# A change to a kernel

A Trainium2 kernel in raw Bass. Each change is traced through the code before it is run; then its result is given, and at the end why.

## The inputs

From the reference program:

~~~python
kernel_name = 'mk_lm_tower_d1_tok_ids1024_r4_4f51e9'
~~~

The reference program's inputs, by name, type and shape:

~~~text
x: int32 [8, 256]
L0_tok_level_emb: float32 [32, 256]
L0_attn_Wq: float32 [256, 256]
L0_attn_bq: float32 [256]
L0_attn_Wk: float32 [256, 256]
L0_attn_bk: float32 [256]
L0_attn_Wv: float32 [256, 256]
L0_attn_bv: float32 [256]
L0_attn_Wo: float32 [256, 256]
L0_attn_bo: float32 [256]
L0_attn_Er: float32 [512, 16]
L0_ffn_norm1_w: float32 [256]
L0_ffn_norm2_w: float32 [256]
L0_ffn_wq: float32 [256, 256]
L0_ffn_wk: float32 [256, 256]
L0_ffn_wv: float32 [256, 256]
L0_ffn_wo: float32 [256, 256]
L0_ffn_router_w: float32 [256, 8]
L0_ffn_sh_gate: float32 [256, 512]
L0_ffn_sh_up: float32 [256, 512]
L0_ffn_sh_down: float32 [512, 256]
L0_ffn_e_gate: float32 [8, 256, 512]
L0_ffn_e_up: float32 [8, 256, 512]
L0_ffn_e_down: float32 [8, 512, 256]
~~~

## The kernel

This version passes the check below. Parts that the changes do not touch are left out, as marked.

~~~python
import concourse.bass as bass
from concourse import mybir
from contextlib import ExitStack
F32 = mybir.dt.float32
F32R = mybir.dt.float32r
BF16 = mybir.dt.bfloat16
I32 = mybir.dt.int32
U32 = mybir.dt.uint32
ALU = mybir.AluOpType
ACT = mybir.ActivationFunctionType
AX = mybir.AxisListType
B, S, D = 8, 256, 256
T = B * S
H, DK = 16, 16
L = 32
E, F = 8, 512
P = 128
NT = T // P
DC = D // P
FC = F // P
# ... lines 21 to 29 left out
NG = H // HG
BP = 4
NQUAD = B // BP
QI = 8
# ... lines 34 to 41 left out
SLOTS_X = (2 * T + E * (P - 1)) // P
# ... lines 43 to 50 left out
class Chain:
    def __init__(self, eng, sem):
        self.eng, self.sem, self.base, self.k, self.trip, self.per = eng, sem, 0, 0, None, 0
# ... lines 54 to 58 left out
    def __call__(self, ins, apart=None):
        ins.then_inc(self.sem, 1)
        self.k += 1
        done = self.base + self.k
        self.eng.wait_ge(self.sem, done if self.trip is None else self.trip * self.per + done)
        if apart is not None:
            self.eng.sem_inc(apart)
def build_program(nc, a, outs):
    ctx = ExitStack()
    with ctx:
        def sem(name):
            return ctx.enter_context(nc.semaphore(name))
# ... lines 71 to 73 left out
        g.sem = sem
        g.ps = ctx.enter_context(nc.psum_tensor("ps", [P, 8, 512], F32))
        g.identF = kept("identF", [P, P], F32)
        g.identB = kept("identB", [P, P], BF16)
        g.negIB = kept("negIB", [P, P], BF16)
        g.xs = nc.dram_tensor("expert_in", [SLOTS_X * P, DX], F32, kind="Internal").ap()
# ... lines 80 to 86 stand in the diff
        g.LG = kept("LG", [P, NT, E], F32)
        g.s_sw, g.s_zd = sem("shared_w"), sem("zeroed")
        g.s_ld = [sem("fa_load" + n) for n in names(LOADS)]
        g.s_w = sem("ex_w")
        g.s_st = [sem("pj_stored" + n) for n in names(2)]
        def kept_right(name, shape):
            return ctx.enter_context(nc.sbuf_tensor(name, shape, F32, side="right"))
        with ExitStack() as mid:
            g.OT = mid.enter_context(nc.sbuf_tensor("OT", [P, NT, NG, P], F32))
            with ExitStack() as upper:
# ... lines 97 to 113 left out
                g.WG = kept_right("WG", [P, E, DC, F])
                full_attention(nc, g, a)
            g.WU, g.WD = kept_right("WU", [P, E, DC, F]), kept_right("WD", [P, E, FC, D])
            g.SG, g.SU, g.SD = kept_right("SG", [P, DC, F]), kept_right("SU", [P, DC, F]), kept_right("SD", [P, FC, D])
# ... lines 118 to 129 left out
def tables(nc, g, a):
    sem, ps = g.sem, g.ps
    s_in = [sem("in_" + n) for n in ("tok", "tab", "w", "er", "id", "wo", "bias", "dump", "const")]
    s_ohb, s_ohx = ([sem("tab_" + n + k) for k in names(2)] for n in ("codes", "onehot"))
    s_dve, s_pool = sem("tab_dve"), sem("tab_pool")
    s_lv, s_lvp, s_oh, s_sq, s_ln, s_keep, s_proj, s_sp, s_turn, s_qkTc, s_ac, s_made, s_idb, s_rs = (
        sem("tab_" + n) for n in "levels levelsB onehot3 square norm kept proj split turned qkTc ac made idb rstd".split())
    with ExitStack() as c:
# ... lines 138 to 140 left out
        acc, Dl, nD, rD, zer = (sb(n, [B, S], F32) for n in ("acc", "Dl", "nD", "rD", "zer"))
# ... lines 142 to 148 left out
        W = sb("W", [P, 3, DC, D], F32)
# ... lines 150 to 168 left out
        with nc.Block() as block:
# ... lines 170 to 184 left out
            def _(act):
                for n, w in enumerate((a["WqT"], a["WkT"], a["WvT"])):
# ... lines 187 to 190 left out
                copy = lambda out, in_: nc.scalar.activation(out, in_, ACT.Copy)
# ... lines 192 to 214 left out
            def _(pool):
# ... lines 216 to 234 left out
                do(G.tensor_tensor(rr[:], emb[:], bo[:], ALU.add))
# ... lines 236 to 239 left out
            def _(dve):
                do = Chain(dve, s_dve)
                V = nc.vector
                do(V.memset(zer[:], 0.0))
                dve.wait_ge(s_in[1], 16)
                do(V.tensor_scalar(emb[:], emb[:], EMB_SCALE, None, ALU.mult))
                do(V.bn_stats(st[:], emb[:]))
                do(V.bn_aggr(mv[:, 0:2], st[:]))
                V.tensor_scalar(mv[:, 2:3], mv[:, 1:2], LN_EPS, None, ALU.add).then_inc(s_ln, 1)
                dve.wait_ge(s_in[4], 16)
                V.tensor_copy(g.identB[:], g.identF[:]).then_inc(s_idb, 1)
                V.tensor_scalar(g.negIB[:], g.identF[:], -1.0, None, ALU.mult).then_inc(s_idb, 1)
                dve.wait_ge(s_rs, 1)
                V.tensor_scalar(xt[:], emb[:], mv[:, 0:1], mv[:, 3:4], ALU.subtract, ALU.mult).then_inc(s_ln, 1)
                dve.wait_ge(s_in[0], 16)
                do(V.tensor_copy(tokf[:], tok[:]))
                do(V.tensor_scalar(acc[:], tokf[:], 41.0, None, ALU.is_equal))
                for close in (93.0, 125.0):
                    do(V.scalar_tensor_tensor(acc[:], tokf[:], close, acc[:], ALU.is_equal, ALU.add))
                do(V.scalar_tensor_tensor(acc[:], tokf[:], 40.0, acc[:], ALU.is_equal, ALU.subtract))
                for opened in (91.0, 123.0):
                    do(V.scalar_tensor_tensor(acc[:], tokf[:], opened, acc[:], ALU.is_equal, ALU.add))
                do(V.tensor_tensor_scan(Dl[:], acc[:], zer[:], 0.0, ALU.add, ALU.add))
                do(V.tensor_scalar(nD[:], Dl[:], -1.0, None, ALU.mult))
                do(V.tensor_scalar(rD[:], Dl[:], -1.0, float(L - 1), ALU.mult, ALU.add))
                do(V.tensor_tensor_scan(acc[:], nD[:], rD[:], 0.0, ALU.max, ALU.min))
                V.tensor_tensor(lev[:], acc[:], Dl[:], ALU.add).then_inc(s_lv, 1)
                dve.wait_ge(s_lv, 1)
                dve.wait_ge(s_in[8], 80)
                V.scalar_tensor_tensor(lev4[:], lev[:].unsqueeze(2).to_broadcast([B, S, HG]), float(HG), h4[:].unsqueeze(1).to_broadcast([B, S, HG]),
                                       ALU.mult, ALU.add).then_inc(s_lv, 1)
                dve.wait_ge(s_in[6], 48)
                for n in range(2):
                    dve.wait_ge(s_proj, n + 2)
                    do(V.tensor_tensor(tab[:, n].rearrange("p g d -> p (g d)"), ps[:, 5 + n, 0:NG * DK], bias[:, n].rearrange("p g d -> p (g d)"), ALU.add))
                split(V, do, tab[:], r1[:], r2[:], [x[:] for x in parts])
                for n in range(SLOTS):
                    at = slice(n * DK, (n + 1) * DK)
                    do(V.tensor_copy(g.QT[:, :, at], parts[LEFT[n]][:, 0]))
                    do(V.tensor_copy(KT[:, :, at], parts[RIGHT[n]][:, 1]))
                dve.wait_ge(s_proj, 4)
                dve.wait_ge(s_rs, 2)
                V.tensor_tensor(g.VT[:, :, 0:DK], ps[:, 7, 0:D].rearrange("p (h d) -> p h d", h=H), biasV[:].rearrange("p (h d) -> p h d", h=H),
                                ALU.add).then_inc(s_sp, 1)
# ... lines 284 to 300 left out
            def _(pe):
                mm = nc.tensor.matmul
# ... lines 303 to 309 left out
                for n in range(2):
                    for k in range(HG):
                        for c_ in range(DC):
                            last = mm(ps[k * L:(k + 1) * L, 5 + n, 0:NG * DK], xT[:, c_], W[:, n, c_, k * NG * DK:(k + 1) * NG * DK],
# ... lines 314 to 369 left out
def level_attention(nc, g):
    sem, ps = g.sem, g.ps
    (s_evac, s_mx, s_tr, s_m, s_qp, s_qb, s_ap, s_ab, s_w, s_ws, s_pv, s_ot) = (
        sem("la_" + n) for n in "evac halfmax turned max q_made q_kept a_made a_kept sums sums_kept out out_kept".split())
    s_built, s_ready, s_exp = ([sem("la_" + n + k) for k in names(2)] for n in ("built", "ready", "exp"))
    s_end = [sem("la_end" + k) for k in names(2)]
    s_ones = sem("la_ones")
    NS = S // QI
    N = NQUAD * NS
    CHUNKS = N // STEPS
    HALF = P // QI
# ... lines 381 to 387 left out
    with ExitStack() as c:
# ... lines 389 to 402 left out
        with nc.Block() as block:
# ... lines 404 to 409 left out
            LATE = NQUAD * 2 - 1
# ... lines 411 to 416 left out
            def _(pe):
                mm = nc.tensor.matmul
                def make_unit(u):
# ... lines 420 to 430 left out
                    mm(ps[0:KP, banks[0]], g.QT[:, grp], rhs, start=True, stop=True).then_inc(s_qp, 1)
                    if need > 0:
                        pe.wait_ge(s_ab, need)
                    mm(ps[0:L3, banks[1]], g.ACP[:, grp], rhs, start=True, stop=True).then_inc(s_ap, 1)
                def build(n, jh):
# ... lines 436 to 443 left out
                    at = slice(k * QI, (k + 1) * QI)
# ... lines 445 to 457 left out
                def subtract_max(n):
                    pe.wait_ge(s_m, n + 1)
# ... lines 460 to 464 left out
                def sum_levels(y, jh):
# ... lines 466 to 473 left out
                    if jh and st == PAIRS - 1:
                        last.then_inc(s_w, 1)
# ... lines 476 to 488 left out
                def weigh_late(b):
                    if b == 0:
                        pe.wait_ge(s_ws, (LATE + 1) * PER)
# ... lines 492 to 525 left out
            def _(act):
                def keep_unit(u):
# ... lines 528 to 530 left out
                    nc.scalar.activation(AQ[:, ch % 2, grp].rearrange("p b i h -> p (b i h)"), ps[0:L3, bank], ACT.Copy).then_inc(s_ab, 1)
                def copy_half(n):
                    act.wait_ge(s_built[0], n + 1)
                    nc.scalar.activation(SA[:, n % 2], ps[:, 2 * (n % 2)], ACT.Copy).then_inc(s_evac, 1)
                def keep_out(r, x):
# ... lines 536 to 538 left out
                    nc.scalar.activation(g.OT[:, t, 2 * gp:2 * gp + 2], OUT.rearrange("p (g i) -> p g i", g=2), ACT.Copy).then_inc(s_ot, 1)
# ... lines 540 to 552 left out
                for b in (1, 3):
                    act.wait_ge(s_end[1], b // 2 + 1)
                    t = ((LATE // 2) * BP + b) * 2 + LATE % 2
                    nc.scalar.activation(g.OT[:, t], ps[:, b].rearrange("p (g i) -> p g i", g=NG), ACT.Copy).then_inc(s_ot, 1)
            @block.vector
            def _(dve):
# ... lines 559 to 567 left out
                def keep_sums(ch):
                    r, part = divmod(ch, PER)
                    dve.wait_ge(s_w, ch + 1)
# ... lines 571 to 575 left out
                for n in range(N):
                    dve.wait_ge(s_tr, n + 1)
                    nc.vector.reduce_max(m[:, n % 2], XT.rearrange("p (q j) -> p q j", q=4), AX.X).then_inc(s_m, 1)
# ... lines 579 to 589 left out
GT = 2
GN = NT // GT
GC = GT * P
def pe_turn_rows(nc, pe, g, s, i):
    if not first(i):
        pe.wait_ge(s.at, i)
# ... lines 596 to 599 left out
def pe_turn_att(nc, pe, g, s, i):
    pe.wait_ge(s.at, i + 1)
# ... lines 602 to 607 left out
def act_keep_att(nc, act, g, s, i, s_h):
# ... lines 609 to 611 left out
    nc.scalar.activation(s.ATT[:], g.ps[:, 2].rearrange("p (c t) -> p c t", c=DC), ACT.Copy).then_inc(s.attc, 1)
def dve_divide_heads(nc, dve, g, s, i):
    dve.wait_ge(s.rows, i + 1)
    if not first(i):
        dve.wait_ge(s.at, i)
# ... lines 617 to 621 left out
    nc.vector.tensor_tensor(s.AT[:].rearrange("p k (h d) -> p (k h) d", d=DK), rows[:, :, 0:DK],
                            s.rec[:].unsqueeze(2).to_broadcast([P, GT * H, DK]), ALU.mult).then_inc(s.at, 1)
def head_buffers(g, c, nc, tag, n=1):
# ... lines 625 to 628 left out
    s.rows, s.recip, s.at, s.att, s.attc = (g.sem(tag + n) for n in ("rows", "recip", "at", "att", "attc"))
    return s
def project(nc, g, a):
    sem, ps = g.sem, g.ps
    (s_h, s_hs, s_var, s_rs, s_x, s_ms, s_r2, s_hn, s_ht, s_htc, s_moved, s_v, s_vk, s_dv, s_half, s_apart) = (
        sem("pj_" + n) for n in "h hs var rs x ms r2 hn ht htc moved v vkept dve half apart".split())
    s_q, s_hi, s_r1, s_mi, s_lo = ([sem("pj_" + n + k) for k in "qk"] for n in ("made_", "high_", "rest_", "mid_", "low_"))
    s_st = g.s_st
    with ExitStack() as c:
# ... lines 638 to 643 left out
        W = sb("W", [P, 3, DC, D], F32)
# ... lines 645 to 647 left out
        with nc.Block() as block:
# ... lines 649 to 684 left out
            def _(pe):
                mm = nc.tensor.matmul
# ... lines 687 to 702 left out
                def query_key(i, n):
                    pe.wait_ge(s_htc, i + 1)
# ... lines 705 to 744 left out
            def _(act):
                def copy(out, in_):
                    return nc.scalar.activation(out, in_, ACT.Copy)
                def residual(i):
                    act.wait_ge(s_h, i + 1)
                    copy(g.HS[:, bass.ds(i * GT, GT)], ps[:, 3].rearrange("p (k d) -> p k d", d=D)).then_inc(s_hs, 1)
                def turned(i):
                    act.wait_ge(s_ht, i + 1)
                    copy(hT[:], ps[:, 4].rearrange("p (c t) -> p c t", c=DC)).then_inc(s_htc, 1)
# ... lines 754 to 761 left out
                def value(i):
                    act.wait_ge(s_v, i + 1)
                    copy(g.V2[:, bass.ds(i * GT, GT)], ps[:, 7].rearrange("p (k h d) -> p k h d", h=H, d=DK)).then_inc(s_vk, 1)
# ... lines 765 to 789 left out
            def _(dve):
# ... lines 791 to 797 left out
                def moments(i):
# ... lines 799 to 802 left out
                    V.tensor_scalar(mv[:, :, 2], mv[:, :, 1], LN_EPS, None, ALU.add).then_inc(s_var, 1)
                def layer_norm(i):
# ... lines 805 to 807 left out
                    V.tensor_scalar(mv[:, :, 4], mv[:, :, 6], RMS_EPS, None, ALU.add).then_inc(s_ms, 1)
                    for k in range(GT):
                        V.tensor_scalar(g.XS[:, bass.ds(i * GT + k, 1), 0:D], g.HS[:, bass.ds(i * GT + k, 1)], mv[:, k, 0:1], mv[:, k, 3:4],
                                        ALU.subtract, ALU.mult).then_inc(s_x, 1)
                def rms_norm(i):
# ... lines 813 to 816 left out
                    for k in range(GT):
                        V.scalar_tensor_tensor(hn[:, k:k + 1], g.XS[:, bass.ds(i * GT + k, 1), 0:D], mv[:, k, 5:6], w1[:].unsqueeze(1),
                                               ALU.mult, ALU.mult).then_inc(s_hn, 1)
# ... lines 820 to 845 left out
def load_packed(g, sp, u, slots=range(SLOTS)):
# ... lines 847 to 852 left out
def full_attention(nc, g, a):
    sem, ps = g.sem, g.ps
    (s_sc, s_max, s_mt, s_mv, s_lg, s_exp, s_pv, s_vs, s_pad) = (
        sem("fa_" + n) for n in "scores max turned moved less exp pv values pad".split())
    s_row, s_ot = ([sem("fa_" + n + k) for k in names(2)] for n in ("row", "out"))
# ... lines 858 to 862 left out
    GROUPS = B * NG
# ... lines 864 to 867 left out
    with ExitStack() as c:
# ... lines 869 to 877 left out
        with nc.Block() as block:
            @block.sync
            def _(sp):
# ... lines 881 to 889 left out
                for e in range(E):
                    sp.dma_start(g.WG[:, e], a["e_gate"][e].rearrange("(c p) f -> p c f", p=P)).then_inc(g.s_w, 16)
            @block.tensor
            def _(pe):
                mm = nc.tensor.matmul
                def scores(x):
# ... lines 896 to 901 left out
                    for half in range(2):
                        last = mm(ps[:, h % 2, half * S:(half + 1) * S], QK[0:KP, b % RB, 0, h, half * P:(half + 1) * P], QK[0:KP, b % RB, 1, h],
                                  start=True, stop=True)
                    last.then_inc(s_sc, 1)
                def less_max(x):
# ... lines 907 to 912 left out
                    for k in range(2):
                        h = 2 * hp + k
                        for jh in range(2):
                            last = mm(ps[:, 2 + 2 * (x % 2) + k, jh * S:(jh + 1) * S], QK[:, b % RB, 1, h, jh * P:(jh + 1) * P], QK[:, b % RB, 0, h],
                                      start=True, stop=True)
                    last.then_inc(s_lg, 1)
                def weigh(y, jhs):
# ... lines 920 to 926 left out
                    for jh in jhs:
                        for k in range(HG):
                            last = mm(ps[32 * k:32 * k + PADV, 6 + y % 2, 0:S],
# ... lines 930 to 945 left out
                weigh(GROUPS - 1, (0, 1))
            @block.gpsimd
            def _(pool):
# ... lines 949 to 960 left out
                def values(b):
                    if b >= 2:
                        pool.wait_ge(s_pv, (b - 1) * NG)
                    nc.gpsimd.tensor_copy(Vs[:, b % 2, :, :, 0:DK], g.V2[:, 2 * b:2 * b + 2]).then_inc(s_vs, 1)
                    pool.wait_ge(s_vs, b + 1)
                for q in range(GROUPS):
# ... lines 967 to 970 left out
            def _(act):
# ... lines 972 to 976 left out
                def keep_out(y):
                    act.wait_ge(s_pv, y + 1)
                    to, src = out_of(y)
                    nc.scalar.activation(to, src, ACT.Copy).then_inc(s_ot[0], 1)
                for q in range(3):
                    max_row(q)
                for x in range(PAIRS):
# ... lines 984 to 989 left out
                    if x % 2 and (x + 5) // 2 < GROUPS:
# ... lines 991 to 993 left out
                keep_out(GROUPS - 2)
            @block.vector
            def _(dve):
# ... lines 997 to 1018 left out
                turn(GROUPS - 1)
                for y in range(B * H // HG - 5, GROUPS, 2):
                    keep_out(y)
def route(nc, g, a):
    sem, ps = g.sem, g.ps
    (s_in, s_h, s_x2, s_var, s_r2, s_hn, s_ht, s_htc, s_lg, s_lgk, s_dv, s_half, s_kept, s_res) = (
        sem("rt_" + n) for n in "in h x2 var r2 hn ht htc logits lkept dve half kept residual".split())
    with ExitStack() as c:
# ... lines 1027 to 1032 left out
        w2, W, rw = sb("w2", [P, D], F32), sb("W", [P, DC, D], F32), sb("rw", [P, DC, E], F32)
        with nc.Block() as block:
            @block.sync
            def _(sp):
                for o, i in ((W, a["wo"]), (w2, a["w2"]), (rw, a["rw"])):
                    sp.dma_start(o[:], i).then_inc(s_in, 16)
                for o, i in ((g.SG, "sh_gate"), (g.SU, "sh_up"), (g.SD, "sh_down")):
                    sp.dma_start(o[:], a[i].rearrange("(c p) f -> p c f", p=P)).then_inc(g.s_sw, 16)
                for e in range(E):
                    for o, i in ((g.WU, "e_up"), (g.WD, "e_down")):
                        sp.dma_start(o[:, e], a[i][e].rearrange("(c p) f -> p c f", p=P)).then_inc(g.s_w, 16)
            @block.gpsimd
            def _(pool):
                nc.gpsimd.memset(half[:], -0.5).then_inc(s_half, 1)
                pool.wait_ge(s_half, 1)
                for t in range(GN):
                    at = slice(t * GT, (t + 1) * GT)
                    pool.wait_ge(s_x2, t + 1)
                    nc.gpsimd.tensor_tensor(g.HS[:, at], g.HS[:, at], X2[:, t % 2], ALU.add).then_inc(s_res, 1)
# ... lines 1052 to 1054 left out
                    nc.gpsimd.tensor_copy(g.XS[:, at, 0:D], hn[:]).then_inc(s_kept, 1)
            @block.tensor
            def _(pe):
                mm = nc.tensor.matmul
                def turn_att(i):
                    pe.wait_ge(s.at, i + 1)
                    if i:
                        pe.wait_ge(s.attc, i)
                    for k in range(GT):
                        for c in range(DC):
                            last = nc.tensor.transpose(ps[:, 2, c * GC + k * P:c * GC + (k + 1) * P], s.AT[:, i % 2, k, c * P:(c + 1) * P], g.identF[:])
                    last.then_inc(s.att, 1)
                def output(i):
# ... lines 1068 to 1070 left out
                    for k in range(GT):
                        for cc in range(DC):
                            last = mm(ps[:, 3, k * D:(k + 1) * D], s.ATT[:, cc, k * P:(k + 1) * P], W[:, cc], start=cc == 0, stop=cc == DC - 1)
                    last.then_inc(s_h, 1)
                def turn_normed(i):
                    pe.wait_ge(s_hn, i * GT + GT)
                    for k in range(GT):
                        for cc in range(DC):
                            last = nc.tensor.transpose(ps[:, 4, cc * GC + k * P:cc * GC + (k + 1) * P], hn[:, k, cc * P:(cc + 1) * P], g.identF[:])
                    last.then_inc(s_ht, 1)
                def logits(i):
                    pe.wait_ge(s_htc, i + 1)
# ... lines 1083 to 1089 stand in the diff
                spin(nc, g, 7, 5)
                turn_att(0)
                spin(nc, g, 7, 2)
                pe_turn_rows(nc, pe, g, s, 2)
                spin(nc, g, 7, 2)
# ... lines 1095 to 1097 left out
                for t in range(GN):
# ... lines 1099 to 1108 left out
                    elif t == GN - 1:
                        spin(nc, g, 7, 5)
                    turn_normed(t)
                spin(nc, g, 7, 3)
                logits(GN - 1)
                spin(nc, g, 7, 3)
            @block.scalar
# ... lines 1116 to 1122 stand in the diff
                    if t + 2 < GN:
                        act_keep_att(nc, act, g, s, t + 2, s_h)
                    turned(t)
            @block.vector
            def _(dve):
                V = nc.vector
                do = Chain(dve, s_dv)
                def moments(i):
# ... lines 1131 to 1135 left out
                    V.tensor_tensor(X2[:, i % 2], ps[:, 3].rearrange("p (k d) -> p k d", d=D), g.XS[:, bass.ds(i * GT, GT), 0:D], ALU.add).then_inc(s_x2, 1)
# ... lines 1137 to 1140 left out
                    do(V.tensor_tensor(mv[:, :, 2], mv[:, :, 0], mv[:, :, 0], ALU.mult))
                    do(V.tensor_tensor(mv[:, :, 2], mv[:, :, 2], mv[:, :, 1], ALU.add))
                    V.tensor_scalar(mv[:, :, 3], mv[:, :, 2], RMS_EPS, None, ALU.add).then_inc(s_var, 1)
                def rms_norm(i):
# ... lines 1145 to 1148 left out
                    for k in range(GT):
                        V.scalar_tensor_tensor(hn[:, k], X2[:, i % 2, k], mv[:, k, 4:5], w2[:], ALU.mult, ALU.mult).then_inc(s_hn, 1)
                def keep_logits(i):
                    dve.wait_ge(s_lg, i + 1)
                    V.tensor_copy(g.LG[:, bass.ds(i * GT, GT)], ps[:, 5, 0:GT * E].rearrange("p (k e) -> p k e", e=E)).then_inc(s_lgk, 1)
                def divide(i):
                    dve.wait_ge(s.rows, i + 1)
                    if i:
                        dve.wait_ge(s.at, i)
# ... lines 1158 to 1162 left out
                    V.tensor_tensor(s.AT[:, i % 2].rearrange("p k (h d) -> p (k h) d", d=DK), rows[:, :, 0:DK],
                                    s.rec[:].unsqueeze(2).to_broadcast([P, GT * H, DK]), ALU.mult).then_inc(s.at, 1)
# ... lines 1165 to 1180 left out
def experts(nc, g, a, outs):
    sem, ps = g.sem, g.ps
    (s_hid, s_sil, s_act_, s_y, s_acc, s_out, s_c, s_m, s_cnt, s_dv, s_pos) = (
        sem("ex_" + n) for n in "hidden silu act y acc out consts member count dve places".split())
    (s_xT, s_xTc, s_g, s_u, s_si, s_h, s_wg, s_wu, s_yd, s_yk, s_pay, s_apart) = (
        sem("slot_" + n) for n in "xT xTc gate up silu hid wgate wup down ykept payload apart".split())
# ... lines 1187 to 1192 stand in the diff
        def sb(n, sh, dt):
            return c.enter_context(nc.sbuf_tensor("ex_" + n, sh, dt))
        WG, WU, WD = g.WG, g.WU, g.WD
        SG, SU, SD = g.SG, g.SU, g.SD
        sil, hidS = sb("sil", [P, 2, 512], F32), sb("hidS", [P, FC, 512], F32)
        v8, ix, es = sb("v8", [P, NT, E], F32), sb("ix", [P, NT, E], U32), sb("es", [P, NT, E], F32)
        fx, p, ed, iota = sb("fx", [P, NT, 2], F32), sb("p", [P, NT, 4], F32), sb("ed", [P, NT], F32), sb("iota", [P, E], F32)
        before, ones, place, tile_no = sb("before", [P, P], F32), sb("ones", [P, P], BF16), sb("place", [P, E, NT], F32), sb("tile_no", [P, NS, E], F32)
        befB, mem = sb("befB", [P, P], BF16), sb("mem", [P, E, NT], BF16)
        tot, run, cnt, base = sb("tot", [P, E, NT], F32), sb("run", [P, E, NT], F32), sb("cnt", [P, E], F32), sb("base", [P, E], F32)
        zer, tl, incl, cmp_ = sb("zer", [P, E * NT], F32), sb("tl", [P, E], F32), sb("incl", [P, E], F32), sb("cmp", [P, E, NT], F32)
        pos, pp, pf, pidx = sb("pos", [P, E, NT], F32), sb("pp", [P, NT, E], F32), sb("pf", [P, 2, NT], F32), sb("pidx", [P, 2, NT], U32)
        ce, ef, eo, eid = sb("ce", [P, NS, E], F32), sb("ef", [P, NS], F32), sb("eo", [1, NS], F32), sb("eid", [1, NS], I32)
        ids = sb("ids", [P, NT], F32)
        XR, xT = sb("XR", [P, 2, DX], F32), sb("xT", [P, 2, DC, P], F32)
        sl, hT, Y = sb("sl", [P, 2, F], F32), sb("hT", [P, 2, FC, P], F32), sb("Y", [P, 2, D], F32)
        part, wt, row, to = sb("part", [P, 2, 2], F32), sb("wt", [P, 2], F32), sb("row", [P, 2], F32), sb("to", [P, 2], U32)
        own = [x[:, 0:2 * DC * F].rearrange("p (w c f) -> p w c f", w=2, c=DC) for x in (
            g.V2[:].rearrange("p t h d -> p (t h d)"), g.XS[:].rearrange("p t d -> p (t d)"))]
        flatG, flatU, flatD = (w[:].rearrange("p e c f -> p (e c f)") for w in (WG, WU, WD))
# ... lines 1213 to 1229 stand in the diff
                    sp.dma_start(XR[:, n], g.xs[bass.ds(s * P, P)]).then_inc(s_x[n], 16)
                load_slot(2, 0)
                with sp.Fori(0, NS // 2 - 1) as t:
                    load_slot(2 * t + 3, 1)
# ... lines 1234 to 1247 stand in the diff
                    if not first(s):
                        pool.wait_ge(s_add[1 - n], before)
                    pool.wait_ge(s_yk, s + 2)
# ... lines 1251 to 1257 stand in the diff
                    add_slot(2 * t + 2, 0, t * 16 + 16)
            @block.tensor
            def _(pe):
                mm = nc.tensor.matmul
                def up(tg, fs):
                    for f in fs:
# ... lines 1264 to 1294 stand in the diff
                pe.wait_ge(s_pos, 2)
                def turn_x(s, x_done):
                    pe.wait_ge(s_x[x_done[0]], x_done[1])
                    if x_done[2]:
                        pe.wait_ge(s_xTc, s - 1)
                    for cc in range(DC):
                        last = nc.tensor.transpose(ps[:, (6, 4)[x_done[0]], cc * P:(cc + 1) * P], XR[:, x_done[0], cc * P:(cc + 1) * P], g.identF[:])
                    last.then_inc(s_xT, 1)
                def gate_up(s, n):
                    pe.wait_ge(s_xTc, s + 1)
                    for k, s_kept, s_done in ((0, s_wg, s_g), (1, s_wu, s_u)):
                        pe.wait_ge(s_kept, s + 1)
                        for f in range(FC):
                            for cc in range(DC):
                                last = mm(ps[:, 2 * k + n, f * P:(f + 1) * P], own[n][:, k, cc, f * P:(f + 1) * P], xT[:, n, cc], start=cc == 0, stop=cc == 1)
                        last.then_inc(s_done, 1)
                def down_slot(s, n, e):
                    pe.wait_ge(s_h, s + 1)
                    pe.wait_ge(s_yk, s + 1)
                    for f in range(FC):
                        last = mm(ps[:, 5, 0:D], hT[:, n, f], flatD[:, bass.ds(e + f * D, D)], start=f == 0, stop=f == FC - 1)
# ... lines 1316 to 1318 left out
                pe.wait_ge(s_acc, 4)
# ... lines 1320 to 1324 left out
                    down_slot(2 * t, 0, expert_of(pe, 2 * t))
                    gate_up(2 * t + 2, 0)
                    if more:
                        turn_x(2 * t + 3, (1, t * 16 + 32, True))
                    down_slot(2 * t + 1, 1, expert_of(pe, 2 * t + 1))
# ... lines 1330 to 1341 stand in the diff
                        A(ed[:], ed[:], ACT.Exp).then_inc(s_ee, 1)
# ... lines 1343 to 1349 stand in the diff
                    e = expert_of(act, s)
                    A(own[n][:, 1].rearrange("p c f -> p (c f)"), flatU[:, bass.ds(e, DC * F)], ACT.Copy).then_inc(s_wu, 1)
                def rows(s, n):
                    act.wait_ge(s_xT, s + 1)
                    A(xT[:, n], ps[:, (6, 4)[n], 0:D].rearrange("p (c i) -> p c i", c=DC), ACT.Copy).then_inc(s_xTc, 1)
                def gate(s, n):
                    act.wait_ge(s_g, s + 1)
                    A(sl[:, n], ps[:, n], ACT.Silu).then_inc(s_si, 1)
                act.wait_ge(s_pos, 2)
                act.wait_ge(g.s_w, 48 * E)
                act.wait_ge(s_hid, 4 * FC)
# ... lines 1361 to 1363 left out
                act.wait_ge(s_sc, NT * 2 * 16)
                keep_up(1, 1)
                gate(0, 0)
                with act.Fori(0, NS // 2 - 1) as t:
                    keep_up(2 * t + 2, 0)
                    gate(2 * t + 1, 1)
                    rows(2 * t + 2, 0)
                    keep_up(2 * t + 3, 1)
                    gate(2 * t + 2, 0)
                    rows(2 * t + 3, 1)
                keep_up(NS - 1, 0)
# ... lines 1375 to 1393 stand in the diff
                    V.tensor_tensor(es[:], v8[:], v8[:, :, 0:1].to_broadcast([P, NT, E]), ALU.subtract).then_inc(s_d, 1)
                    do(V.tensor_copy(fx[:], ix[:, :, 0:2]))
                    dve.wait_ge(s_c, 80)
# ... lines 1397 to 1406 stand in the diff
                    do(V.tensor_tensor(p[:, :, 2], es[:, :, 1], p[:, :, 1], ALU.mult))
                    V.tensor_tensor(ed[:], p[:, :, 2], p[:, :, 1], ALU.subtract).then_inc(s_dd, 1)
                    dve.wait_ge(s_ee, 1)
                    do(V.tensor_scalar(p[:, :, 3], ed[:], 1.0, None, ALU.add))
                    do(V.reciprocal(g.share[:, :, 0], p[:, :, 3]))
                    do(V.tensor_tensor(g.share[:, :, 1], g.share[:, :, 0], ed[:], ALU.mult))
                    do(V.tensor_copy(g.XS[:, :, D], ids[:]))
                    do(V.tensor_copy(g.XS[:, :, D + 1], fx[:, :, 0]))
                    do(V.tensor_copy(g.XS[:, :, D + 2:D + 4], g.share[:]))
                def places():
                    dve.wait_ge(s_cnt, 1)
                    do(V.tensor_copy(flat(tot), ps[:, 7, P:2 * P]))
                    do(V.tensor_tensor_scan(flat(run), flat(tot), zer[:], 0.0, ALU.add, ALU.add))
                    do(V.memset(base[:, 0:1], 0.0))
                    do(V.tensor_copy(base[:, 1:E], run[:, 0:E - 1, NT - 1]))
                    do(V.tensor_tensor(cnt[:], run[:, :, NT - 1], base[:], ALU.subtract))
                    do(V.tensor_tensor(cmp_[:], per_e(cnt), place[:], ALU.is_gt))
                    do(V.reduce_sum(tl[:], cmp_[:], AX.X))
                    do(V.tensor_tensor_scan(incl[:], tl[:], zer[:, 0:E], 0.0, ALU.add, ALU.add))
                    do(V.tensor_tensor(cnt[:], incl[:], tl[:], ALU.subtract))
                    do(V.scalar_tensor_tensor(base[:], cnt[:], float(P), base[:], ALU.mult, ALU.subtract))
                    do(V.tensor_tensor(pos[:], run[:], tot[:], ALU.subtract))
                    do(V.tensor_tensor(flat(pos), flat(pos), ps[:, 7, 0:P], ALU.add))
                    do(V.tensor_tensor(pos[:], pos[:], per_e(base), ALU.add))
                def chosen():
                    for n in range(2):
                        do(V.tensor_tensor(pp[:], pos[:].rearrange("p e t -> p t e"), g.pick[:, n], ALU.mult))
                        do(V.reduce_sum(pf[:, n], pp[:], AX.X))
                    V.tensor_copy(pidx[:], pf[:]).then_inc(s_pos, 1)
                def owners():
                    do(V.tensor_tensor(ce[:], tile_no[:], incl[:].unsqueeze(1).to_broadcast([P, NS, E]), ALU.is_ge))
                    do(V.reduce_sum(ef[:], ce[:], AX.X))
                    do(V.tensor_scalar(ef[:], ef[:], float(E - 1), None, ALU.min))
                    do(V.tensor_scalar(eo[:], ef[0:1], float(DC * F), None, ALU.mult))
                    V.tensor_copy(eid[:], eo[:]).then_inc(s_pos, 1)
                def hidden(s, n):
                    dve.wait_ge(s_u, s + 1)
                    dve.wait_ge(s_si, s + 1)
                    V.tensor_tensor(hT[:, n].rearrange("p f i -> p (f i)"), ps[:, 2 + n], sl[:, n], ALU.mult).then_inc(s_h, 1)
                def keep_gate(s, n):
                    if not isinstance(s, int) or s > 1:
# ... lines 1448 to 1475 stand in the diff
                    V.scalar_tensor_tensor(part[:, n, 0:1], XR[:, n, D + 1:D + 2], own, XR[:, n, D + 2:D + 3], ALU.is_equal, ALU.mult)
                    do(V.scalar_tensor_tensor(part[:, n, 1:2], XR[:, n, D + 1:D + 2], own, XR[:, n, D + 3:D + 4], ALU.not_equal, ALU.mult))
                    V.tensor_copy(row[:, n:n + 1], XR[:, n, D:D + 1]).then_inc(s_pay, 1)
                    do(V.tensor_tensor(wt[:, n:n + 1], part[:, n, 0:1], part[:, n, 1:2], ALU.add))
                def keep_y(s, n, added):
# ... lines 1481 to 1484 left out
                    V.tensor_scalar(Y[:, n], ps[:, 5, 0:D], wt[:, n:n + 1], None, ALU.mult).then_inc(s_yk, 1)
                dve.wait_ge(s_sc, NT * 2 * 16)
                keep_gate(1, 1)
# ... lines 1488 to 1490 left out
                keep_gate(2, 0)
                def trip(t, more):
                    hidden(2 * t + 1, 1)
                    if more:
                        keep_gate(2 * t + 3, 1)
# ... lines 1496 to 1498 left out
                    if more:
                        keep_gate(2 * t + 4, 0)
                    keep_y(2 * t + 1, 1, t * 16)
                    if more:
                        payload(2 * t + 3, 1, t * 16 + 32)
                trip(0, True)
                with dve.Fori(1, NS // 2 - 1) as t:
                    do.enter(t - 1, 6)
# ... lines 1507 to 1513 stand in the diff
    from concourse.bass_utils import run_bass_kernel_spmd
    def given(name):
        return np.asarray(inputs[name])
    def rows(w):
        return np.ascontiguousarray(w.reshape(DC, P, -1).transpose(1, 0, 2))
# ... lines 1519 to 1522 left out
    arrays = dict(
        before=np.triu(np.ones((P, P), np.float32), 1),
        place=np.ascontiguousarray(np.broadcast_to(P * np.arange(NT, dtype=np.float32), (P, E, NT))),
        tile_no=np.ascontiguousarray(np.broadcast_to(np.repeat(np.arange(SLOTS_X, dtype=np.float32), E).reshape(1, SLOTS_X, E), (P, SLOTS_X, E))),
        ids=np.arange(T, dtype=np.float32).reshape(NT, P).T.copy(),
# ... lines 1528 to 1532 left out
        iota=np.ascontiguousarray(np.broadcast_to(np.arange(E, dtype=np.float32), (P, E))),
# ... lines 1534 to 1543 left out
        rw=rows(given("L0_ffn_router_w")),
# ... lines 1545 to 1551 left out
~~~

## The check

Each version is built for the chip and then run in the instruction-level simulator with its race detector on. The run must end, and the outputs must be finite and agree with the reference within bounds. A version can fail by a data race, a semaphore race, a deadlock, NaN or inf, wrong values, a read of memory that it has not written, or a refusal by the build. The simulator fills memory that was never written with NaN and refuses most reads of bytes that still belong to an earlier tile. The race detector takes semaphore waits and drains, with what follows from them, as order. Queue order serves between TensorE's matmuls and transposes, except in the row-tile case below; on another engine it does not order a compute instruction's write after an earlier compute instruction's read, whatever the distance. It also counts as data races, when nothing orders them, two engines on one PSUM bank and 32-partition quadrant, reads included; two matmuls from different row tiles of one tiling mode into one bank and quadrant; and two Pool instructions in which different Q7 cores both read or both write the same 16 partitions, the cores being counted from each operand's start partition. A wait on an engine's compute instruction covers its earlier compute instructions. Most reads of SBUF or PSUM bytes last written under another tensor's name are refused, padding included.

## Change 1, to the kernel above

~~~diff
--- before.py
+++ after.py
@@ -80,7 +80,7 @@
         g.qd = nc.dram_tensor("qk_parts", [2, 3, D, T], BF16, kind="Internal").ap()
         g.HS = kept("HS", [P, NT, D], F32)
         g.V2 = kept("V2", [P, NT, H, DK], F32)
-        g.H2T = g.V2[:].rearrange("p t h d -> p (t h d)").rearrange("p (c t) -> p c t", c=DC)
+        g.H2T = g.V2[:].rearrange("p t h d -> p (t h d)").rearrange("p (q c t) -> p q c t", c=DC, t=2 * P)
         g.XS = kept("XS", [P, NT, DX], F32)
         g.pick = kept("pick", [P, 2, NT, E], F32)
         g.share = kept("share", [P, NT, 2], F32)
@@ -1083,7 +1083,7 @@
                     pe.wait_ge(s_lgk, i + 1)
                     for k in range(GT):
                         for cc in range(DC):
-                            last = mm(ps[:, 5, k * E:(k + 1) * E], g.H2T[:, cc, i * GC + k * P:i * GC + (k + 1) * P], rw[:, cc], start=cc == 0, stop=cc == DC - 1)
+                            last = mm(ps[:, 5, k * E:(k + 1) * E], g.H2T[:, i, cc, k * P:(k + 1) * P], rw[:, cc], start=cc == 0, stop=cc == DC - 1)
                     last.then_inc(s_lg, 1)
                 pe_turn_rows(nc, pe, g, s, 0)
                 pe_turn_rows(nc, pe, g, s, 1)
@@ -1116,7 +1116,7 @@
             def _(act):
                 def turned(i):
                     act.wait_ge(s_ht, i + 1)
-                    nc.scalar.activation(g.H2T[:, :, i * GC:(i + 1) * GC], ps[:, 4].rearrange("p (c t) -> p c t", c=DC), ACT.Copy).then_inc(s_htc, 1)
+                    nc.scalar.activation(g.H2T[:, i], ps[:, 4].rearrange("p (c t) -> p c t", c=DC), ACT.Copy).then_inc(s_htc, 1)
                 act_keep_att(nc, act, g, s, 0, s_h)
                 act_keep_att(nc, act, g, s, 1, s_h)
                 for t in range(GN):
@@ -1187,6 +1187,7 @@
     s_d, s_e, s_dd, s_ee = (sem("top_" + n) for n in "diff exp diff2 exp2".split())
     s_x = [sem("slot_x" + n) for n in names(2)]
     s_sc = sem("ex_scattered")
+    s_back, s_last = sem("ex_back"), sem("ex_last")
     s_add = [sem("slot_added" + n) for n in names(2)]
     NS = SLOTS_X
     with ExitStack() as c:
@@ -1213,17 +1214,21 @@
         def expert_of(eng, s):
             return eng.value_load(eid[0:1, bass.ds(s, 1)], min_val=0, max_val=(E - 1) * DC * F)
         ov = outs[0:T].rearrange("(t p) d -> p t d", p=P)
+        HALF = NT - 2
+        GROUPS = [slice(4 * tg, min(4 * tg + 4, HALF)) for tg in range(4)]
+        LATE = (7, 4, 6, 1)
         with nc.Block() as block:
             @block.sync
             def _(sp):
                 for o, i in ((before, "before"), (place, "place"), (tile_no, "tile_no"), (iota, "iota"), (ids, "ids")):
                     sp.dma_start(o[:], a[i]).then_inc(s_c, 16)
+                sp.dma_start(ov[:, HALF:NT], g.HS[:, HALF:NT]).then_inc(s_out, 16)
                 sp.wait_ge(s_sc, NT * 2 * 16)
                 for n in range(2):
                     sp.dma_start(XR[:, n], g.xs[n * P:(n + 1) * P]).then_inc(s_x[n], 16)
-                for tg in range(4):
+                for tg, at in enumerate(GROUPS):
                     sp.wait_ge(s_acc, tg + 1)
-                    sp.dma_start(ov[:, 4 * tg:4 * tg + 4], g.HS[:, 4 * tg:4 * tg + 4]).then_inc(s_out, 16)
+                    sp.dma_start(ov[:, at], g.HS[:, at]).then_inc(s_out, 16)
                 def load_slot(s, n):
                     sp.wait_ge(s_xT, s - 1)
                     sp.wait_ge(s_pay, s - 1)
@@ -1234,14 +1239,21 @@
                     load_slot(2 * t + 4, 0)
                 for n in range(2):
                     sp.wait_ge(s_add[n], (NS + 1 - n) // 2 * 16)
+                sp.dma_start(g.HS[:, HALF:NT], ov[:, HALF:NT]).then_inc(s_back, 16)
+                for k in range(2):
+                    sp.wait_ge(s_last, k + 1)
+                    sp.dma_start(ov[:, HALF + k], g.HS[:, HALF + k]).then_inc(s_out, 16)
+                sp.wait_ge(s_out, 16 * 7)
             @block.gpsimd
             def _(pool):
                 pool.wait_ge(s_pos, 1)
                 for t in range(NT):
                     for n in range(2):
                         k = 2 * t + n
-                        if k % 3 == 0:
-                            pool.wait_ge(s_act_, min(FC + 2 + k // 3, 4 * FC))
+                        if k == 10:
+                            pool.wait_ge(s_act_, 2 * FC - 1)
+                        elif k == 21:
+                            pool.wait_ge(s_act_, 2 * FC + 2)
                         nc.gpsimd.indirect_dma_start(out=g.xs, out_offset=bass.IndirectOffsetOnAxis(ap=pidx[:, n, t:t + 1], axis=0),
                                                      in_=g.XS[:, t], in_offset=None).then_inc(s_sc, 16)
                 def add_slot(s, n, before):
@@ -1251,7 +1263,7 @@
                     pool.sem_inc(s_apart)
                     nc.gpsimd.indirect_dma_start(out=outs, out_offset=bass.IndirectOffsetOnAxis(ap=to[:, n:n + 1], axis=0),
                                                  in_=Y[:, n], in_offset=None, compute_op=ALU.add).then_inc(s_add[n], 16)
-                pool.wait_ge(s_out, 64)
+                pool.wait_ge(s_out, 80)
                 add_slot(0, 0, 0)
                 with pool.Fori(0, NS // 2) as t:
                     add_slot(2 * t + 1, 1, t * 16 + 16)
@@ -1264,31 +1276,48 @@
                         n = tg * FC + f
                         if n >= 2:
                             pe.wait_ge(s_act_, n - 1)
+                        q = slice(2 * tg, GROUPS[tg].stop // 2)
+                        w_ = (q.stop - q.start) * 2 * P
                         for w, bk in ((SG, 2 * (n % 2)), (SU, 2 * (n % 2) + 1)):
                             for cc in range(DC):
-                                last = mm(ps[:, bk], w[:, cc, f * P:(f + 1) * P], g.H2T[:, cc, tg * 512:(tg + 1) * 512], start=cc == 0, stop=cc == 1)
+                                last = mm(ps[:, bk, 0:w_].rearrange("p (q t) -> p q t", t=2 * P), w[:, cc, f * P:(f + 1) * P], g.H2T[:, q, cc],
+                                          start=cc == 0, stop=cc == 1)
                         last.then_inc(s_hid, 1)
+                def up_late(f):
+                    if f == FC - 1:
+                        pe.wait_ge(s_si, NS - 1)
+                    for k, w in enumerate((SG, SU)):
+                        for cc in range(DC):
+                            last = mm(ps[:, LATE[f], k * 2 * P:(k + 1) * 2 * P], w[:, cc, f * P:(f + 1) * P], g.H2T[:, HALF // 2, cc],
+                                      start=cc == 0, stop=cc == 1)
+                    last.then_inc(s_hid, 1)
+                def down_late():
+                    for k in range(2):
+                        for f in range(FC):
+                            if k == 0:
+                                pe.wait_ge(s_act_, 4 * FC + f + 1)
+                            last = mm(ps[:, 3 - k, 0:D], hidS[:, f, k * P:(k + 1) * P], SD[:, f], start=f == 0, stop=f == FC - 1)
+                        last.then_inc(s_y, 1)
                 def down(tg):
                     pe.wait_ge(s_act_, FC * (tg + 1))
                     if tg:
                         pe.wait_ge(s_acc, tg)
-                    for k in range(4):
+                    for k in range(GROUPS[tg].stop - 4 * tg):
                         for f in range(FC):
                             last = mm(ps[:, 4 + k // 2, (k % 2) * D:(k % 2 + 1) * D], hidS[:, f, k * P:(k + 1) * P], SD[:, f], start=f == 0, stop=f == 3)
                     last.then_inc(s_y, 1)
                 pe.wait_ge(g.s_sw, 48)
                 up(0, range(FC))
+                pe.wait_ge(s_m, 2)
+                memf = mem[:].rearrange("p e t -> p (e t)")
+                mm(ps[:, 7, 0:P], befB[:], memf, start=True, stop=True)
+                mm(ps[:, 7, P:2 * P], ones[:], memf, start=True, stop=True).then_inc(s_cnt, 1)
                 for tg in range(4):
                     if tg < 3:
                         up(tg + 1, (0,))
                     else:
                         spin(nc, g, 6, 5)
                     down(tg)
-                    if tg == 0:
-                        pe.wait_ge(s_m, 2)
-                        memf = mem[:].rearrange("p e t -> p (e t)")
-                        mm(ps[:, 7, 0:P], befB[:], memf, start=True, stop=True)
-                        mm(ps[:, 7, P:2 * P], ones[:], memf, start=True, stop=True).then_inc(s_cnt, 1)
                     if tg < 3:
                         up(tg + 1, range(1, FC))
                 pe.wait_ge(g.s_w, 48 * E)
@@ -1330,12 +1359,16 @@
                 with pe.Fori(0, NS // 2 - 1) as t:
                     trip(t, True)
                 trip(NS // 2 - 1, False)
+                up_late(0)
                 down_slot(NS - 1, 0, expert_of(pe, NS - 1))
+                for f in range(1, FC):
+                    up_late(f)
+                down_late()
             @block.scalar
             def _(act):
                 A = nc.scalar.activation
                 for n in range(4 * FC):
-                    if n == FC:
+                    if n == FC - 1:
                         act.wait_ge(s_d, 1)
                         A(es[:], es[:], ACT.Exp).then_inc(s_e, 1)
                         act.wait_ge(s_dd, 1)
@@ -1343,7 +1376,8 @@
                     act.wait_ge(s_hid, n + 1)
                     if n >= 2:
                         act.wait_ge(s_act_, n - 1)
-                    A(sil[:, n % 2], ps[:, 2 * (n % 2)], ACT.Silu).then_inc(s_sil, 1)
+                    w_ = 512 if n < 3 * FC else 2 * P
+                    A(sil[:, n % 2, 0:w_], ps[:, 2 * (n % 2), 0:w_], ACT.Silu).then_inc(s_sil, 1)
                 def keep_up(s, n):
                     if not isinstance(s, int) or s > 1:
                         act.wait_ge(s_u, s - 1)
@@ -1375,19 +1409,25 @@
                 gate(NS - 2, 1)
                 rows(NS - 1, 0)
                 gate(NS - 1, 0)
+                for f in range(FC):
+                    n = 4 * FC + f
+                    act.wait_ge(s_hid, n + 1)
+                    act.wait_ge(s_act_, n - 1)
+                    A(sil[:, n % 2, 0:2 * P], ps[:, LATE[f], 0:2 * P], ACT.Silu).then_inc(s_sil, 1)
             @block.vector
             def _(dve):
                 V = nc.vector
                 do = Chain(dve, s_dv)
                 def acc(tg):
                     dve.wait_ge(s_y, tg + 1)
-                    V.tensor_tensor(g.HS[:, 4 * tg:4 * tg + 4], ps[:, 4:6].rearrange("p a (k d) -> p (a k) d", d=D),
-                                    g.HS[:, 4 * tg:4 * tg + 4], ALU.add).then_inc(s_acc, 1)
+                    at = GROUPS[tg]
+                    V.tensor_tensor(g.HS[:, at], ps[:, 4:4 + (at.stop - at.start) // 2].rearrange("p a (k d) -> p (a k) d", d=D),
+                                    g.HS[:, at], ALU.add).then_inc(s_acc, 1)
                 V.memset(sl[0:1, 0, 0:1], 0.0).then_inc(s_yk, 1)
                 flat = lambda x: x[:].rearrange("p e t -> p (e t)")
                 per_e = lambda x: x[:].unsqueeze(2).to_broadcast([P, E, NT])
                 def largest(f):
-                    for t in range(f * NT // FC, (f + 1) * NT // FC):
+                    for t in range(f * NT // 2, (f + 1) * NT // 2):
                         do(V.max(v8[:, t], g.LG[:, t]))
                         do(V.max_index(ix[:, t], v8[:, t], g.LG[:, t]))
                 def picks():
@@ -1397,10 +1437,9 @@
                     for n in range(2):
                         do(V.tensor_tensor(g.pick[:, n], iota[:].unsqueeze(1).to_broadcast([P, NT, E]),
                                            fx[:, :, n:n + 1].to_broadcast([P, NT, E]), ALU.is_equal))
-                    V.memset(ones[:], 1.0).then_inc(s_m, 1)
-                    do(V.memset(zer[:], 0.0))
                     do(V.tensor_copy(befB[:], before[:]))
                     V.tensor_tensor(mem[:].rearrange("p e t -> p t e"), g.pick[:, 0], g.pick[:, 1], ALU.add).then_inc(s_m, 1)
+                def shares():
                     dve.wait_ge(s_e, 1)
                     do(V.reduce_sum(p[:, :, 0], es[:], AX.X))
                     do(V.reciprocal(p[:, :, 1], p[:, :, 0]))
@@ -1448,28 +1487,34 @@
                         dve.wait_ge(s_g, s - 1)
                     e = expert_of(dve, s)
                     V.tensor_copy(own[n][:, 0].rearrange("p c f -> p (c f)"), flatG[:, bass.ds(e, DC * F)]).then_inc(s_wg, 1)
-                for tg in range(4):
+                def hid(n, w_):
+                    dve.wait_ge(s_sil, n + 1)
+                    V.tensor_tensor(hidS[:, n % FC, 0:w_], ps[:, 2 * (n % 2) + 1, 0:w_], sil[:, n % 2, 0:w_], ALU.mult).then_inc(s_act_, 1)
+                largest(0)
+                V.memset(ones[:], 1.0).then_inc(s_m, 1)
+                do(V.memset(zer[:], 0.0))
+                hid(0, 512)
+                largest(1)
+                hid(1, 512)
+                picks()
+                hid(2, 512)
+                shares()
+                hid(3, 512)
+                places()
+                chosen()
+                owners()
+                for tg in range(1, 4):
+                    acc(tg - 1)
                     for f in range(FC):
-                        n = tg * FC + f
-                        dve.wait_ge(s_sil, n + 1)
-                        if tg:
-                            dve.wait_ge(s_y, tg)
-                        V.tensor_tensor(hidS[:, f], ps[:, 2 * (n % 2) + 1], sil[:, n % 2], ALU.mult).then_inc(s_act_, 1)
-                        if tg == 0:
-                            largest(f)
-                        elif n == FC:
-                            places()
-                        elif n == FC + 1:
-                            chosen()
-                        elif n == FC + 2:
-                            owners()
-                    if tg == 0:
-                        picks()
-                    if tg == 3:
-                        dve.wait_ge(g.s_w, 48 * E)
-                        dve.wait_ge(s_pos, 2)
-                        keep_gate(0, 0)
-                    acc(tg)
+                        hid(tg * FC + f, 512 if tg < 3 else 2 * P)
+                dve.wait_ge(g.s_w, 48 * E)
+                dve.wait_ge(s_pos, 2)
+                keep_gate(0, 0)
+                acc(3)
+                def hid_late(f):
+                    n = 4 * FC + f
+                    dve.wait_ge(s_sil, n + 1)
+                    V.tensor_tensor(hidS[:, f, 0:2 * P], ps[:, LATE[f], 2 * P:4 * P], sil[:, n % 2, 0:2 * P], ALU.mult).then_inc(s_act_, 1)
                 def payload(s, n, loaded):
                     dve.wait_ge(s_x[n], loaded)
                     own = ef[:, bass.ds(s, 1)]
@@ -1507,7 +1552,14 @@
                     trip(t, True)
                 do.leave(NS // 2 - 2)
                 trip(NS // 2 - 1, False)
+                hid_late(0)
                 keep_y(NS - 1, 0, NS // 2 * 16)
+                for f in range(1, FC):
+                    hid_late(f)
+                dve.wait_ge(s_back, 16)
+                for k in range(2):
+                    dve.wait_ge(s_y, 4 + k + 1)
+                    V.tensor_tensor(g.HS[:, HALF + k], ps[:, 3 - k, 0:D], g.HS[:, HALF + k], ALU.add).then_inc(s_last, 1)
 def kernel(**inputs):
     import numpy as np
     import concourse.bacc as bacc
~~~

### Trace

1. The hunks in order.
- `g.H2T` becomes [P, q=8, c=2, t=256] over `V2`. Route's `logits` and `turned` index it by pair `i`.
- Semaphores `s_back` and `s_last` are new. `HALF`=14, `GROUPS` = 0:4, 4:8, 8:12, 12:14, and `LATE`=(7,4,6,1).
- Sync: an early store of `HS` tiles 14-15, stores by group, then a readback, two final stores and a wait for `s_out` 112.
- Pool: two pacing waits instead of many, and `s_out` 80 instead of 64.
- PE: `up` takes pairs, the count matmuls move before `down(0)`, and `up_late` and `down_late` are new.
- ACT: the exponentials move to n=3, widths vary, and four late Silu ops are added.
- DVE: `largest` runs in halves, `picks` is split into `picks` and `shares`, and `hid`, `hid_late` and the final adds are new.

2. Layout. `V2` holds 16*256 = 4096 elements per partition, and 8*2*256 = 4096. Route writes `g.H2T[:, i]` for i=0..7 as [P,2,256] from a 512-column bank, and `logits(i)` reads the same block. `up(0)` reads q 0:2, giving 512 columns. `up(3)` has q = 6:7 and `w_`=256. The outputs have the same [q,256] shapes and stay inside one bank. Pair 7 is tiles 14 and 15.

3. Does the slot phase destroy pair 7 before `up_late` reads it? `own[0]` covers elements 0 to 2*DC*F = 2048 of `V2`. Pair 7 is elements 3584 to 4095, so it survives. Pairs 0 to 3 are overwritten by `keep_gate(0, 0)`, which follows hid(15), hence `s_sil` 16, hence `s_hid` 16. ACT's copies into `own[0]` wait for `s_hid, 4 * FC`. All early reads are finished by then.

4. Start of the experts block, as a deadlock test.
- DVE does largest(0), the memset of `ones` (`s_m` 1), then hid(0), which needs `s_sil` 1.
- PE n=2 needs `s_act_` 1 and n=3 needs 2. DVE gives these with hid(0) and hid(1) before any wait on PE's counts.
- `picks` gives `s_d` and then `s_m` 2. hid(2) needs `s_sil` 3, and ACT runs n=2 before its wait for `s_d`.
- At n=3 ACT makes `s_e`. `shares` then gives `s_dd` and ACT gives `s_ee`. PE n=3 is allowed by `s_act_` 2, so hid(3) gets `s_sil` 4.
- `places` waits for `s_cnt` 1. PE reaches the count matmuls after up(0) and needs only `s_m` 2.

No cycle appears.

5. Are `befB`, `ones` and `mem` ready for PE? `befB` is written through `do` after `dve.wait_ge(s_c, 80)`. `ones` is earlier on the same engine than the `mem` add, whose increment makes `s_m` 2. Waiting on that instruction covers both. `largest(0)` and `largest(1)` cover tiles 0:8 and 8:16, all through `do`. `XS` columns D onward are filled in `shares`, before `chosen` increments `s_pos`, which Pool awaits.

6. The removed `dve.wait_ge(s_y, tg)` protected `hidS` against `down(tg-1)`. Now `acc(tg - 1)` comes first in the loop and waits for `s_y` at `tg`: acc(0) waits for 1 before hid(4), and acc(2) waits for 3 before hid(12). PE's `down(1)` needs `s_act_` 8 and `s_acc` 1, both available. n=6 needs `s_act_` 5, from hid(4) after acc(0), which needs only down(0). `down(3)` uses bank 4 for two tiles, and acc(3) reads `ps[:, 4:5]`, [P,2,256], into tiles 12:14.

7. Pool waits. `s_act_` 7 at k=10 and 10 at k=21 come from hids that do not depend on the scatters. They are pacing only: the data dependence is `s_pos`.

8. End phase, with NS = 5112//128 = 39 and last slot 38 on n=0. `up_late(0)` writes bank 7. Its earlier DVE reads in `places` precede `s_pos` 2, awaited by PE. Bank 4 held turn_x(37), and gate_up(37) waited for `s_xTc` 38. Bank 6 held turn_x(38), covered by `s_xTc` 39. Bank 1 held the gate of slot 37, read by ACT, which makes `s_si` 38, exactly the `NS - 1` awaited for f=3. Each late bank is therefore free.

9. Two accumulation groups share each late bank, at columns 0:256 and 256:512. The Trainium skill's PSUM page says `first_mm` clears bits over the bank and not data. The Silu half has finished both `cc` steps before the second group's start, so its sum stays. ACT reads the bank after `s_hid`; DVE reads it after `s_sil`, so those two do not meet there.

10. Late counts. `s_hid` runs 17..20. ACT n=16..19 waits for `s_act_` 15..18. `s_sil` runs 17..20 and hid_late raises `s_act_` to 17..20, which `down_late` awaits one by one. Could the interleaving lock? PE issues up_late(0) before down_slot(38), so hid_late(0) can run. down_slot(38) needs `s_yk` 39, from keep_y(37) in the trip before, and `s_h` 39. The middle lines of DVE's trip are left out. hidden(38) must fall inside the last trip, as no printed line after it supplies `s_h` 39. keep_y(38) then runs, and up_late(1..3) feed the rest.

11. `down_late` writes bank 3, then bank 2, last used for the up halves of slots 37 and 38. hidden(37) and hidden(38) precede hid_late(0) on DVE, whose `s_act_` 17 is awaited first. `hidS` was last read by down(3), and acc(3) waited for `s_y` 4. `SG`, `SU` and `SD` have no later printed writer. `s_y` becomes 5 and 6, matching `4 + k + 1`. While DVE reads bank 3, PE is in bank 2.

12. Output path. The early store plus four group stores give `s_out` 80, awaited by Pool before any accumulate. Sync waits for 320 on `s_add[0]` and 304 on `s_add[1]` before reading `ov[:, 14:16]` back. Could this write of `HS` race with the first store's read? `s_out` 80, then Pool, then `s_add` orders them. DVE adds after `s_back` 16; each final store waits for `s_last` 1 or 2, after the readback landed. The total is 5+2 = 7 stores, 112. Values: residual plus experts plus shared expert, each once.

13. Sums and legality. DVE's final adds take one PSUM and one SBUF input. Two semaphores are added and no buffer grows. Trip-relative `do` counts inside the loops are unchanged; the bodies of `enter` and `leave` are not printed.

14. No fault was found. The riskiest new access is `up_late(3)` into bank 1 while ACT may still read the gate of slot 37, closed by `pe.wait_ge(s_si, NS - 1)`. The readback into `HS` comes next, closed by the `s_add` waits. The forecast is a pass, with the remaining doubt in the omitted trip lines.

Verdict before the run: it passes the check (chance of passing: 86 in 100).

### Result

The version passed the check.

## Why change 1 passed

A near version failed with a data race:

~~~text
PsumBankConflict: PSUM bank conflict (core 0): DVE READ(ps) and the earlier PE WRITE(ps) both use PSUM bank 3, partitions 0-31, and nothing orders them: the earlier instruction is PE instruction #5345 and engine DVE is only synchronized with PE instructions through #5341.
Prior Instruction I-9684 :  PE Matmult out=[dt.float32@ps_set+1792:[[4096, 128], [1, 256]]] in=[dt.float32@SD_set+768:[[1024, 128], [1, 256]], dt.float32@ex_hidS_set+1664:[[2048, 128], [1, 128]]] start_tensor_calc=False stop_tensor_calc=True tile_size=(128, 128) tile_position=(0, 0)  update:S[ex_y]++1
[cut]
~~~

From that version to this one:

~~~diff
--- before.py
+++ after.py
@@ -1297,5 +1297,5 @@
                             if k == 0:
                                 pe.wait_ge(s_act_, 4 * FC + f + 1)
-                            last = mm(ps[:, 3, k * D:(k + 1) * D], hidS[:, f, k * P:(k + 1) * P], SD[:, f], start=f == 0, stop=f == FC - 1)
+                            last = mm(ps[:, 3 - k, 0:D], hidS[:, f, k * P:(k + 1) * P], SD[:, f], start=f == 0, stop=f == FC - 1)
                         last.then_inc(s_y, 1)
                 def down(tg):
@@ -1560,5 +1560,5 @@
                 for k in range(2):
                     dve.wait_ge(s_y, 4 + k + 1)
-                    V.tensor_tensor(g.HS[:, HALF + k], ps[:, 3, k * D:(k + 1) * D], g.HS[:, HALF + k], ALU.add).then_inc(s_last, 1)
+                    V.tensor_tensor(g.HS[:, HALF + k], ps[:, 3 - k, 0:D], g.HS[:, HALF + k], ALU.add).then_inc(s_last, 1)
 def kernel(**inputs):
     import numpy as np
~~~

The easiest place to break is the tail, where DVE adds tile `HALF` while PE still computes tile `HALF + 1`. DVE waits with `dve.wait_ge(s_y, 4 + k + 1)`, so at k=0 it starts once `s_y` is 5, and nothing makes PE stop.

The passing version writes `ps[:, 3 - k, 0:D]` and reads the same expression. DVE reads bank 3 while PE fills bank 2, and bank 2 is read only at `s_y` 6.

The near version kept both halves in bank 3. Its message names the k=1, f=3 matmul: output offset 1792 = 3·512 + 256, `SD_set+768` = 3·256, `ex_hidS_set+1664` = 3·512 + 128. DVE was synchronized only through PE instruction #5341, four before #5345. The DVE access is therefore likely the k=0 add.

The deciding rule comes from the check and its message: two engines on one bank and quadrant need an order, even at disjoint columns. The Trainium skill's PSUM page says the same of the chip, where such a collision raises an error and can return wrong data.

The trace in hindsight. The forecast was right. Step 11 decided it: `s_y` 5 and 6 match `4 + k + 1`, and "While DVE reads bank 3, PE is in bank 2" is the separation the near version lacked. Step 14 ranked bank 1 and the `HS` readback as riskier, but both closures hold: gate(37) makes `s_si` 38 = `NS - 1`, and the readback waits for 320 and 304.

One sentence of step 3 is false in a detail: `keep_gate(0, 0)` writes only `own[0][:, 0]`, which is elements 0 to 1023 of `V2`, so it overwrites pairs 0 and 1. Pairs 2 and 3 lie under `own[0][:, 1]`, which ACT's `keep_up` writes. The conclusion stands, because step 3 also covers ACT's copies with the wait for `s_hid, 4 * FC`.

Steps 10 and 11 rest on left-out lines for the place of hidden(38) in the last trip, and step 13 leaves the `enter` and `leave` bodies open. The pass settles those doubts for the check. The chip was not run.

To carry over. When a PE loop signals each of several results and another engine reads one while PE computes the next, check that the results lie in different PSUM banks (or quadrants), since disjoint columns of one bank are not enough.
